# A change to a kernel

A Trainium2 kernel in raw Bass. Each change is traced through the code before it is run; then its result is given, and at the end why.

## The inputs

From the reference program:

~~~python
kernel_name = 'mk_decoder_postln_d2_seqx_r4_07c817'
~~~

The reference program's inputs, by name, type and shape:

~~~text
x: float32 [16, 256, 256]
ctx_1024: float32 [16, 256, 256]
L0_attn_wq: float32 [256, 64]
L0_attn_bq: float32 [64]
L0_attn_wqc: float32 [64, 128]
L0_attn_bqc: float32 [128]
L0_attn_wqr: float32 [256, 128]
L0_attn_bqr: float32 [128]
L0_attn_wkv: float32 [256, 64]
L0_attn_bkv: float32 [64]
L0_attn_wkr: float32 [256, 128]
L0_attn_bkr: float32 [128]
L0_attn_wkc: float32 [64, 128]
L0_attn_bkc: float32 [128]
L0_attn_wv: float32 [64, 256]
L0_attn_bv: float32 [256]
L0_attn_wo: float32 [256, 256]
L0_attn_bo: float32 [256]
L0_xattn_wq: float32 [256, 256]
L0_xattn_wk: float32 [256, 256]
L0_xattn_wv: float32 [256, 256]
L0_xattn_wo: float32 [256, 256]
L0_ffn_w_gate: float32 [1024, 256]
L0_ffn_w_up: float32 [1024, 256]
L0_ffn_w_down: float32 [256, 1024]
L1_attn_norm_scale: float32 [256]
L1_attn_in_w: float32 [512, 256]
L1_attn_in_b: float32 [512]
L1_attn_dw_w: float32 [256, 1, 3]
L1_attn_dw_b: float32 [256]
L1_attn_pw_w: float32 [256, 256]
L1_attn_pw_b: float32 [256]
L1_attn_f_win: float32 [64, 256]
L1_attn_f_wout: float32 [256, 64]
L1_attn_f_logA: float32 [64]
L1_attn_f_B: float32 [64]
L1_attn_f_C: float32 [64]
L1_attn_f_logdt: float32 []
L1_attn_b_win: float32 [64, 256]
L1_attn_b_wout: float32 [256, 64]
L1_attn_b_logA: float32 [64]
L1_attn_b_B: float32 [64]
L1_attn_b_C: float32 [64]
L1_attn_b_logdt: float32 []
L1_attn_out_w: float32 [256, 256]
L1_attn_out_b: float32 [256]
L1_xattn_W_q: float32 [256, 256]
L1_xattn_b_q: float32 [256]
L1_xattn_W_k: float32 [256, 256]
L1_xattn_b_k: float32 [256]
L1_xattn_W_v: float32 [256, 256]
L1_xattn_b_v: float32 [256]
L1_ffn_w1_w: float32 [1024, 256]
L1_ffn_w1_s: float32 [1024]
L1_ffn_w2_w: float32 [1024, 256]
L1_ffn_w2_s: float32 [1024]
L1_ffn_h1_w: float32 [1024, 1024]
L1_ffn_h1_s: float32 [1024]
L1_ffn_h2_w: float32 [1024, 1024]
L1_ffn_h2_s: float32 [1024]
L1_ffn_w3_w: float32 [256, 1024]
L1_ffn_w3_s: float32 [256]
~~~

## The kernel

This version passes the check below. Parts that the changes do not touch are left out, as marked.

~~~python
from contextlib import ExitStack
import numpy as np
import concourse.bass as bass
from concourse import mybir
P = 128
B, S, D = 16, 256, 256
TT = S // P
DT = D // P
H, HD = 16, 16
PAIRS = H // 2
SLOT = P // 2
QUAD = SLOT // HD
GROUPS, GH = 8, 2
CHAINS = 2
CB = 8 // CHAINS
STEPS = B // CHAINS
LATENT = 64
INNER = 1024
IT = INNER // P
STATES = 64
BANK = 512
# ... lines 22 to 29 left out
AX = mybir.AxisListType
def f32(ap):
    return ap.bitcast(F32)
def product(nc, out, left, right, start, stop, whole=None, **kw):
# ... lines 34 to 39 left out
        last = nc.tensor.matmul(out, l, r, start=start and n == 0, stop=stop and n == len(passes) - 1, **kw)
    return last
def halves(pair, *index):
    return pair[0][index], pair[1][index]
# ... lines 44 to 49 left out
def constants():
    ident = np.eye(P, dtype=np.float32)
# ... lines 52 to 59 left out
    for t in range(4):
        for e in range(2):
            for d in range(HD):
                row = 32 * t + HD * e + d
                for v, parts in enumerate(((0, 1), (2,), (0, 2), (1,))):
                    for part in parts:
                        stack[row, v, t, SLOT * e + HD * part + d] = 1.0
# ... lines 67 to 73 stand in the diff
def split_weights(nc, core, name, jobs, lo_used=None):
    with ExitStack() as mem:
        def sb(name_of, shape, dt=F32):
            return mem.enter_context(nc.sbuf_tensor(f"{name}_{name_of}", shape, dt))
        raw = [sb(f"raw{n}", hi.shape) for n, (_, hi, _) in enumerate(jobs)]
        units = [(n, c) for n, (_, hi, _) in enumerate(jobs) for c in range(hi.shape[1])]
        loaded = [core.semaphore(f"{name}_loaded{u}") for u in range(len(units))]
        hi_done, lo_done = core.semaphore(f"{name}_hi_done"), core.semaphore(f"{name}_lo_done")
        if lo_used is not None:
            found, ones, count = sb("found", [P, len(units)]), sb("ones", [P, 1]), sb("count", [1, 1])
            summed, found_ready, counted = (core.semaphore(f"{name}_{n}") for n in ("summed", "found_ready", "counted"))
        with nc.Block() as block:
            @block.sync
            def _(sp):
                for u, (n, c) in enumerate(units):
                    sp.dma_start(raw[n][:, c], jobs[n][0][:, c]).then_inc(loaded[u], 16)
            @block.scalar
            def _(act):
                def sum_lo(u):
                    n, c = units[u]
                    act.wait_ge(lo_done, u + 1)
                    nc.scalar.activation(raw[n][:, c], f32(jobs[n][2][:, c]), ACT.Abs, accum_out=found[:, u:u + 1]).then_inc(summed, 1)
                for u, (n, c) in enumerate(units):
                    act.wait_ge(loaded[u], 16)
                    nc.scalar.copy(jobs[n][1][:, c], raw[n][:, c]).then_inc(hi_done, 1)
# ... lines 99 to 103 left out
            def _(dve):
                for u, (n, c) in enumerate(units):
                    dve.wait_ge(hi_done, u + 1)
                    nc.vector.tensor_sub(jobs[n][2][:, c], raw[n][:, c], f32(jobs[n][1][:, c])).then_inc(lo_done, 1)
# ... lines 108 to 115 left out
            if lo_used is not None:
                @block.tensor
                def _(pe):
                    pe.wait_ge(found_ready, 1)
                    nc.tensor.matmul(core.ps[0:1, 0, 0:len(units)], ones[:], found[:], start=True, stop=True).then_inc(counted, 1)
# ... lines 121 to 126 left out
class Core:
    def semaphore(self, name):
        self.stage_semaphores.append(self.nc.alloc_semaphore(name=name))
        return self.stage_semaphores[-1]
# ... lines 131 to 139 left out
        last = nc.vector.bn_aggr(core.moments[:, t, :], core.stats[:, t, :])
# ... lines 141 to 147 left out
        last = nc.vector.tensor_scalar(outs[t], core.rows[:, t, :], core.moments[:, t, 0:1],
                                       core.rstd[:, t:t + 1], ALU.subtract, ALU.mult)
# ... lines 150 to 154 left out
def rstd_steps(nc, core, pool, mean_ready, rstd_ready, j, tiles, with_offset=False):
# ... lines 156 to 160 left out
    last = nc.gpsimd.tensor_tensor(core.rstd[:, 0:tiles], core.shifted[:, 0:tiles], core.minus_half[:, 0:tiles], ALU.pow)
    if with_offset:
        pool.drain()
        last = nc.gpsimd.tensor_tensor(core.offset[:, 0:tiles], core.minus_mean[:, 0:tiles], core.rstd[:, 0:tiles], ALU.mult)
    last.then_inc(rstd_ready, 1)
def tile_of(core, i, t):
    return core.X[:, i, t * D:(t + 1) * D]
def head_attention(nc, core, w, ctx_dram, first):
    tag = "latent" if first else "cross"
    ps, ident, ident16, masks = core.ps, core.ident, core.ident16, core.masks
    with ExitStack() as mem:
        def sb(name, shape, dt=F32):
            return mem.enter_context(nc.sbuf_tensor(f"{tag}_{name}", shape, dt))
        def sem(name):
            return core.semaphore(f"{tag}_{name}")
        def pair(name, shape):
            return sb(name + "_hi", shape, F32R), sb(name + "_lo", shape, F32R)
# ... lines 178 to 225 left out
            weights_in, hi_done = sem("weights_in"), sem("hi_done")
            with nc.Block() as block:
                @block.sync
                def _(sp):
                    for dst, src in loads:
                        sp.dma_start(dst, src).then_inc(weights_in, 16)
                @block.scalar
                def _(act):
                    act.wait_ge(weights_in, 16 * len(loads))
                    for hi, lo, src in splits:
                        nc.scalar.copy(hi, src).then_inc(hi_done, 1)
                    nc.scalar.copy(pick[:], raw_pick[:])
# ... lines 238 to 248 left out
        xT = chained(pair, "xT", [P, DT, S])
        qk = chained(pair, "qk", [P, 2, 2, S])
        stacked = chained(sb, "stacked", [P, PAIRS, 2, S], F32R)
        values = chained(sb, "values", [P, TT, H, P])
        part_max = chained(sb, "part_max", [P, GROUPS, 3 * GH])
        neg_max = chained(sb, "neg_max", [P, TT, H])
        max_parts = chained(sb, "max_parts", [P, TT, 2 * H], F32R)
        maxT = chained(sb, "maxT", [2 * H, S], F32R)
        probs = chained(sb, "probs", [P, 2, GH * (S + P)])
# ... lines 258 to 260 left out
        mixedT = [(hi[:, 0], lo[:, 0]) for hi, lo in qk]
# ... lines 262 to 271 left out
        ctx_in = [sem(f"ctx_in{e}") for e in range(CHAINS)]
        x_copied, x_biased, rows_added = sem("x_copied"), sem("x_biased"), sem("rows_added")
        xT_raw, xT_hi, xT_ready = sem("xT_raw"), sem("xT_hi"), sem("xT_ready")
        cT_hi, cT_ready = sem("cT_hi"), sem("cT_ready")
        latent_raw, latent_act, latent_ready = sem("latent_raw"), sem("latent_act"), sem("latent_ready")
        rope_raw, rope_biased, rope_done = sem("rope_raw"), sem("rope_biased"), sem("rope_done")
        content_raw, values_raw, values_ready = sem("content_raw"), sem("values_raw"), sem("values_ready")
        qk_act, k_act, qk_ready = sem("qk_act"), sem("k_act"), sem("qk_ready")
        stack_raw, stacked_in = sem("stack_raw"), sem("stacked_in")
        scored, max_taken = sem("scored"), sem("max_taken")
        max_split, maxT_raw, maxT_ready = sem("max_split"), sem("maxT_raw"), sem("maxT_ready")
        shifted, exped, weighed = sem("shifted"), sem("exped"), sem("weighed")
        normed, mixedT_hi, mixedT_ready = sem("normed"), sem("mixedT_hi"), sem("mixedT_ready")
        projected, mean_ready, rstd_ready = sem("projected"), sem("mean_ready"), sem("rstd_ready")
        ALL = slice(None)
        def bank(e, b, width=S):
            return ps[:, CB * e + b, :].rearrange("p (a s) -> p a s", s=width)
        XT_BANK, VAL_BANK, LAT_BANK, ROPE_BANK = 0, 1, 2, 3
# ... lines 290 to 301 left out
        with nc.Block() as block:
# ... lines 303 to 412 left out
                def query_scores(e, g, j):
                    if g >= 2:
                        pe.wait_ge(max_taken, nth(j, e, g - 2, GROUPS))
                    score_group(e, g, 2 * (g % 2), 0).then_inc(scored, 1)
                def turn_maxima(e, j):
                    pe.wait_ge(max_split, nth(j, e))
                    for t in range(TT):
                        last = nc.tensor.transpose(ps[0:2 * H, CB * e + MAXT_BANK, t * P:(t + 1) * P], f32(max_parts[e][:, t, :]), ident[:])
                    last.then_inc(maxT_raw, 1)
# ... lines 422 to 486 left out
                def split_context(e, j):
                    act.wait_ge(ctx_in[e], 16 * j + 16)
                    nc.scalar.copy(cT[e][0][:], c_in[e][:]).then_inc(cT_hi, 1)
# ... lines 490 to 503 left out
                def mixed_hi(e, c, j):
                    act.wait_ge(normed, nth(j, e, 2 * c + 1, H // QUAD))
                    nc.scalar.copy(mixedT[e][0][:, c], mixedT_f[e][:, c]).then_inc(mixedT_hi, 1)
# ... lines 507 to 568 left out
            def _(dve):
                def split_context(e, j):
                    dve.wait_ge(cT_hi, nth(j, e))
                    nc.vector.tensor_sub(cT[e][1][:], c_in[e][:], f32(cT[e][0][:])).then_inc(cT_ready, 1)
# ... lines 573 to 599 left out
                def mixed_lo(e, c, j):
                    dve.wait_ge(mixedT_hi, nth(j, e, c, DT))
                    nc.vector.tensor_sub(mixedT[e][1][:, c], mixedT_f[e][:, c], f32(mixedT[e][0][:, c])).then_inc(mixedT_ready, 1)
# ... lines 603 to 703 left out
                if first:
                    turn_by_rope(0, 0)
                    turn_by_rope(1, 0)
                for e in chains:
# ... lines 708 to 713 stand in the diff
    TILES = B * TT
    with ExitStack() as mem:
        def sb(name, shape, dt=F32):
            return mem.enter_context(nc.sbuf_tensor(f"quant_{name}", shape, dt))
        def sem(name):
            return core.semaphore(f"quant_{name}")
        gate_w, up_w, down_w = sb("gate_w", [P, DT, INNER], BF16), sb("up_w", [P, DT, INNER], BF16), sb("down_w", [P, IT, D], BF16)
        raw = sb("raw", [P, 6, INNER])
        flat = [t[:].rearrange("p c n -> p (c n)") for t in (gate_w, up_w, down_w)]
        sums, ones = sb("sums", [P, 6]), sb("ones", [P, P])
        w_sum, w_scale, w_out, inv_scale = (sb(n, [P, 3]) for n in ("w_sum", "w_scale", "w_out", "inv_scale"))
# ... lines 725 to 733 left out
        x_measured, x_rounded, x_turned, xT_ready, in_scaled = (sem(n) for n in ("x_measured", "x_rounded", "x_turned", "xT_ready", "in_scaled"))
        gate_raw, up_raw, gated, hidden_ready, h_measured, h_rounded = (sem(n) for n in ("gate_raw", "up_raw", "gated", "hidden_ready", "h_measured", "h_rounded"))
        h_turned, hT_ready, down_raw, row_added = (sem(n) for n in ("h_turned", "hT_ready", "down_raw", "row_added"))
        mean_ready, rstd_ready, normalized = (sem(n) for n in ("mean_ready", "rstd_ready", "normalized"))
# ... lines 738 to 742 left out
        with nc.Block() as block:
            @block.sync
            def _(sp):
                for u in range(6):
                    source = weights[u // 2].rearrange("p c n -> p (c n)")
                    sp.dma_start(raw[:, u, :], source[:, (u % 2) * INNER:(u % 2 + 1) * INNER]).then_inc(raw_in[u], 16)
            @block.tensor
            def _(pe):
                def turn_state(i):
# ... lines 752 to 811 left out
                def normalize(i, e):
                    act.wait_ge(rstd_ready, i + 1)
                    for t in range(TT):
                        n = TT * e + t
                        nc.scalar.activation(tile_of(core, i, t), core.rows[:, n, :], ACT.Identity, scale=core.rstd[:, n:n + 1], bias=core.offset[:, n:n + 1])
# ... lines 817 to 946 left out
    ps = core.ps
    RMS_EPS, SMALL_A = 1e-6, 1e-6
    with ExitStack() as mem:
        def sb(name, shape, dt=F32):
            return mem.enter_context(nc.sbuf_tensor(f"ssm_{name}", shape, dt))
        def sem(name):
            return core.semaphore(f"ssm_{name}")
        def pair(name, shape):
            return sb(name + "_hi", shape, F32R), sb(name + "_lo", shape, F32R)
# ... lines 956 to 969 left out
        normed = sb("normed", [P, CHAINS * TT, D])
        xT, conv_p, mixed, gated_p = (chained(pair, n, [P, DT, S]) for n in ("xT", "conv_p", "mixed", "gated_p"))
# ... lines 972 to 977 left out
        xT_raw, xT_hi, xT_ready, x_raw, z_raw, x_padded, gate_ready = (sem(n) for n in (
            "xT_raw", "xT_hi", "xT_ready", "x_raw", "z_raw", "x_padded", "gate_ready"))
# ... lines 980 to 982 left out
        gated_done, gated_hi, gated_ready, out_raw, rows_added, mean_ready, rstd_ready = (sem(n) for n in (
            "gated_done", "gated_hi", "gated_ready", "out_raw", "rows_added", "mean_ready", "rstd_ready"))
# ... lines 985 to 989 left out
        half = (slice(0, STATES), slice(STATES, P))
# ... lines 991 to 999 left out
            def _(sp):
                for dst, src in loads:
                    sp.dma_start(dst, src).then_inc(params_in, 16)
# ... lines 1003 to 1232 left out
    ps = core.ps
    scale = D ** -0.5
    with ExitStack() as mem:
        def sb(name, shape, dt=F32):
            return mem.enter_context(nc.sbuf_tensor(f"full_{name}", shape, dt))
        def sem(name):
            return core.semaphore(f"full_{name}")
        def pair(name, shape):
            return sb(name + "_hi", shape, F32R), sb(name + "_lo", shape, F32R)
        w_q, w_k, w_v = (pair(n, [P, DT, D]) for n in ("w_q", "w_k", "w_v"))
# ... lines 1243 to 1247 left out
        c_in = chained(sb, "c_in", [P, DT, S])
        xT, cT, q, k = (chained(pair, n, [P, DT, S]) for n in ("xT", "cT", "q", "k"))
        v_f, v = chained(sb, "v_f", [P, TT, D]), chained(pair, "v", [P, TT, D])
        neg_max, bias, sums, inv_sum = (chained(sb, n, [P, TT]) for n in ("neg_max", "bias", "sums", "inv_sum"))
        probs, probsT = chained(sb, "probs", [P, TT, S]), chained(pair, "probsT", [P, TT, S])
        biases_in, x_copied = sem("biases_in"), sem("x_copied")
        ctx_in = [sem(f"ctx_in{e}") for e in chains]
        xT_raw, xT_hi, xT_ready, cT_hi, cT_ready = (sem(n) for n in ("xT_raw", "xT_hi", "xT_ready", "cT_hi", "cT_ready"))
        q_raw, k_raw, v_raw, q_hi, k_hi, q_ready, k_ready, v_biased, v_hi, v_ready = (sem(n) for n in (
            "q_raw", "k_raw", "v_raw", "q_hi", "k_hi", "q_ready", "k_ready", "v_biased", "v_hi", "v_ready"))
        scored, bias_ready, exped, pT_raw, pT_hi, pT_ready, out_raw, rows_added, mean_ready, rstd_ready = (sem(n) for n in (
            "scored", "bias_ready", "exped", "pT_raw", "pT_hi", "pT_ready", "out_raw", "rows_added", "mean_ready", "rstd_ready"))
# ... lines 1260 to 1332 left out
                def split_context(j):
                    for e in chains:
                        act.wait_ge(ctx_in[e], 16 * j + 16)
                        nc.scalar.copy(cT[e][0][:], c_in[e][:]).then_inc(cT_hi, 1)
# ... lines 1337 to 1369 left out
            def _(pool):
                with pool.Fori(0, STEPS) as j:
                    rstd_steps(nc, core, pool, mean_ready, rstd_ready, j, CHAINS * TT)
                    pool.drain()
            @block.vector
            def _(dve):
                def split_context(j):
                    for e in chains:
                        dve.wait_ge(cT_hi, nth(j, e))
                        nc.vector.tensor_sub(cT[e][1][:], c_in[e][:], f32(cT[e][0][:])).then_inc(cT_ready, 1)
# ... lines 1380 to 1430 left out
def feed_forward(nc, core, w):
    ps = core.ps
    CH = 2 * S
    CHUNKS, CT = B * S // CH, CH // P
    LAST = CHUNKS - 1
    ALL = slice(None)
# ... lines 1437 to 1442 left out
        for tiles in ((0, 1), *((o,) for o in range(2, IT))):
# ... lines 1444 to 1453 left out
        def sb(name, shape, dt=F32):
            return mem.enter_context(nc.sbuf_tensor(f"ffn_a_{name}", shape, dt))
        def sem(name):
            return core.semaphore(f"ffn_a_{name}")
        def pair(name, shape):
            return sb(name + "_hi", shape, F32R), sb(name + "_lo", shape, F32R)
# ... lines 1460 to 1464 left out
        xT = pair("xT", [P, DT, CH])
# ... lines 1466 to 1468 left out
        scales_in, x_copied, x_turned, xT_hi, xT_ready = sem("scales_in"), sem("x_copied"), sem("x_turned"), sem("xT_hi"), sem("xT_ready")
# ... lines 1470 to 1580 left out
    with ExitStack() as mem:
        def sb(name, shape, dt=F32):
            return mem.enter_context(nc.sbuf_tensor(f"ffn_b_{name}", shape, dt))
        def sem(name):
            return core.semaphore(f"ffn_b_{name}")
        def pair(name, shape):
            return sb(name + "_hi", shape, F32R), sb(name + "_lo", shape, F32R)
# ... lines 1588 to 1599 left out
        down_raw, mean_ready, rstd_ready = (sem(n) for n in ("down_raw", "mean_ready", "rstd_ready"))
        H2_BANK, Y_BANK = 0, 4
        with nc.Block() as block:
# ... lines 1603 to 1655 left out
            def _(pool):
                with pool.Fori(0, CHUNKS) as j:
                    rstd_steps(nc, core, pool, mean_ready, rstd_ready, j, CT)
                    pool.drain()
            @block.vector
            def _(dve):
# ... lines 1662 to 1665 left out
                def chunk_steps(j, last_chunk):
# ... lines 1667 to 1674 left out
                    for b in range(CT // TT):
                        tiles = slice(TT * b, TT * (b + 1))
# ... lines 1677 to 1687 left out
def decoder(nc, a, out):
    with ExitStack() as sems, ExitStack() as mem:
        core = Core()
        core.nc, core.stage_semaphores = nc, []
        core.X = mem.enter_context(nc.sbuf_tensor("state", [P, B, TT * D], F32))
        core.ps = mem.enter_context(nc.psum_tensor("ps", [P, 8, BANK], F32))
        def small(name, shape, dt=F32):
            return mem.enter_context(nc.sbuf_tensor(name, shape, dt))
# ... lines 1696 to 1701 left out
        core.x_in = sems.enter_context(nc.semaphore("x_in"))
        core.X_IN = 16 * B
        const_in = sems.enter_context(nc.semaphore("const_in"))
        with nc.Block() as block:
            @block.sync
            def _(sp):
                sp.dma_start(core.ident[:], a["c_ident"]).then_inc(const_in, 16)
                sp.dma_start(core.mask_f[:, 0, :], a["c_mask"][0]).then_inc(const_in, 16)
                sp.dma_start(core.mask_f[:, 1, :], a["c_mask"][1]).then_inc(const_in, 16)
                for b in range(B):
                    sp.dma_start(core.X[:, b, :].rearrange("p (t d) -> p t d", d=D), a["x"][b].rearrange("(t p) d -> p t d", p=P)).then_inc(core.x_in, 16)
            @block.vector
            def _(dve):
                nc.vector.memset(core.eps[:], LN_EPS)
                nc.vector.memset(core.zeros[:], 0.0)
                nc.vector.memset(core.minus_half[:], -0.5)
                dve.wait_ge(const_in, 48)
                nc.vector.tensor_copy(core.ident16[:], core.ident[:])
                for n in range(2):
# ... lines 1721 to 1727 stand in the diff
        state_space(nc, core, {k[8:]: v for k, v in a.items() if k.startswith("L1_attn")})
        core.end_stage()
        full_attention(nc, core, {k[9:]: v for k, v in a.items() if k.startswith("L1_xattn")}, a["ctx_1024"])
        core.end_stage()
        feed_forward(nc, core, {k[7:]: v for k, v in a.items() if k.startswith("L1_ffn")})
        core.end_stage()
        out_done = sems.enter_context(nc.semaphore("out_done"))
        with nc.Block() as block:
            @block.sync
            def _(sp):
                for b in range(B):
                    sp.dma_start(out[b].rearrange("(t p) d -> p t d", p=P), core.X[:, b, :].rearrange("p (t d) -> p t d", d=D)).then_inc(out_done, 16)
                sp.wait_ge(out_done, 16 * B)
INPUTS = 'x ctx_1024 L0_attn_wq L0_attn_bq L0_attn_wqc L0_attn_bqc L0_attn_wqr L0_attn_bqr L0_attn_wkv L0_attn_bkv L0_attn_wkr L0_attn_bkr L0_attn_wkc L0_attn_bkc L0_attn_wv L0_attn_bv L0_attn_wo L0_attn_bo L0_xattn_wq L0_xattn_wk L0_xattn_wv L0_xattn_wo L0_ffn_w_gate L0_ffn_w_up L0_ffn_w_down L1_attn_norm_scale L1_attn_in_w L1_attn_in_b L1_attn_dw_w L1_attn_dw_b L1_attn_pw_w L1_attn_pw_b L1_attn_f_win L1_attn_f_wout L1_attn_f_logA L1_attn_f_B L1_attn_f_C L1_attn_f_logdt L1_attn_b_win L1_attn_b_wout L1_attn_b_logA L1_attn_b_B L1_attn_b_C L1_attn_b_logdt L1_attn_out_w L1_attn_out_b L1_xattn_W_q L1_xattn_b_q L1_xattn_W_k L1_xattn_b_k L1_xattn_W_v L1_xattn_b_v L1_ffn_w1_w L1_ffn_w1_s L1_ffn_w2_w L1_ffn_w2_s L1_ffn_h1_w L1_ffn_h1_s L1_ffn_h2_w L1_ffn_h2_s L1_ffn_w3_w L1_ffn_w3_s'.split()
TURNED = """L0_xattn_wq L0_xattn_wk L0_xattn_wv L0_xattn_wo L0_ffn_w_gate L0_ffn_w_up L0_ffn_w_down
L1_attn_in_w L1_attn_pw_w L1_attn_f_win L1_attn_b_win L1_attn_out_w L1_xattn_W_q L1_xattn_W_k L1_xattn_W_v
# ... lines 1744 to 1751 stand in the diff
        return value.T.reshape(-1, P, value.shape[0]).transpose(1, 0, 2)
    if name in COLUMNS:
        return value.reshape(-1, P).T
    if name == "L1_attn_dw_w":
        return value.reshape(DT, P, -1).transpose(1, 0, 2)
# ... lines 1757 to 1761 left out
def kernel(**inputs):
# ... lines 1763 to 1766 left out
    for name, value in [(n, inputs[n]) for n in INPUTS] + list(constants().items()):
        value = np.ascontiguousarray(laid_out(name, value))
# ... lines 1769 to 1773 left out
~~~

## The check

Each version is built for the chip and then run in the instruction-level simulator with its race detector on. The run must end, and the outputs must be finite and agree with the reference within bounds. A version can fail by a data race, a semaphore race, a deadlock, NaN or inf, wrong values, a read of memory that it has not written, or a refusal by the build. The simulator fills memory that was never written with NaN and refuses most reads of bytes that still belong to an earlier tile. The race detector takes semaphore waits and drains, with what follows from them, as order. Queue order serves between TensorE's matmuls and transposes, except in the row-tile case below; on another engine it does not order a compute instruction's write after an earlier compute instruction's read, whatever the distance. It also counts as data races, when nothing orders them, two engines on one PSUM bank and 32-partition quadrant, reads included; two matmuls from different row tiles of one tiling mode into one bank and quadrant; and two Pool instructions in which different Q7 cores both read or both write the same 16 partitions, the cores being counted from each operand's start partition. A wait on an engine's compute instruction covers its earlier compute instructions. Most reads of SBUF or PSUM bytes last written under another tensor's name are refused, padding included.

## Change 1, to the kernel above

~~~diff
--- before.py
+++ after.py
@@ -67,7 +67,12 @@
     pick = np.zeros((2 * H, H, P), np.float32)
     for h in range(H):
         pick[h, h] = pick[H + h, h] = 1.0
+    ones = np.zeros((2, 2, 8, PAIRS, 2, S), np.float32)
+    for p in range(PAIRS):
+        for a in range(2):
+            ones[p // 4, :, 2 * (p % 4) + a, p, a] = 1.0
     return {
+        "c_ones": ones.reshape(2 * H, PAIRS, 2, S),
         "c_ident": ident, "c_mask": mask, "c_rope": rope.astype(np.float32),
         "c_stack": stack.reshape(P, 16 * P), "c_pick": pick.reshape(2 * H, H * P),
     }
@@ -708,6 +713,482 @@
                     values_projected(e, 0)
                     heads_lo(e, 0)
                 over_pairs(dve, pair_steps)
+def piped_attention(nc, core, w, ctx_dram):
+    ps, ident, ident16, masks = core.ps, core.ident, core.ident16, core.masks
+    scale = HD ** -0.5
+    QUADS = H // 4
+    HALF = PAIRS // 2
+    ROWS = 3 * HD
+    with ExitStack() as mem:
+        def sb(name, shape, dt=F32):
+            return mem.enter_context(nc.sbuf_tensor(f"cross_{name}", shape, dt))
+        def sem(name):
+            return core.semaphore(f"cross_{name}")
+        def pair(name, shape):
+            return sb(name + "_hi", shape, F32R), sb(name + "_lo", shape, F32R)
+        w_q, w_k, w_v, w_out = (pair(n, [P, DT, D]) for n in ("w_q", "w_k", "w_v", "w_out"))
+        queries = [sb(f"queries{n}", [P, PAIRS, S], F32R) for n in range(3)]
+        keys = [sb(f"keys{n}", [P, PAIRS, 2, S], F32R) for n in range(3)]
+        values = [sb(f"values{n}", [P, TT, H, 2 * HD]) for n in range(3)]
+        split_in = nc.dram_tensor("cross_split", [2, 2, 2, 2, P, S], F32, kind="Internal").ap()
+        ones_rows = nc.dram_tensor("cross_ones", [2 * H, PAIRS, 2, S], F32, kind="Internal").ap()
+        weights_in, hi_done, ones_staged, ones_in, cleared = (sem(n) for n in ("weights_in", "hi_done", "ones_staged", "ones_in", "cleared"))
+        with ExitStack() as staging:
+            jobs = []
+            for name, part in (("wq", w_q), ("wk", w_k), ("wv", w_v), ("wo", w_out)):
+                raw = staging.enter_context(nc.sbuf_tensor(f"cross_raw_{name}", [P, DT, D], F32))
+                jobs.append((w[name], raw, part))
+            with nc.Block() as block:
+                @block.sync
+                def _(sp):
+                    for src, raw, _ in jobs:
+                        sp.dma_start(raw[:], src).then_inc(weights_in, 16)
+                    sp.dma_start(ones_rows, w["c_ones"]).then_inc(ones_staged, 16)
+                    sp.wait_ge(ones_staged, 16)
+                    sp.wait_ge(cleared, 6)
+                    for n in range(3):
+                        sp.dma_start(f32(keys[n][2 * ROWS:P].rearrange("p a b s -> p (a b s)")), ones_rows.rearrange("p a b s -> p (a b s)")).then_inc(ones_in, 16)
+                    sp.wait_ge(ones_in, 48)
+                @block.scalar
+                def _(act):
+                    act.wait_ge(weights_in, 16 * len(jobs))
+                    for _, raw, (hi, _) in jobs:
+                        nc.scalar.copy(hi[:], raw[:]).then_inc(hi_done, 1)
+                @block.vector
+                def _(dve):
+                    for n in range(3):
+                        nc.vector.memset(f32(queries[n][:]), 0.0).then_inc(cleared, 1)
+                    nc.vector.memset(f32(keys[0][:]), 0.0).then_inc(cleared, 1)
+                    dve.wait_ge(weights_in, 16 * len(jobs))
+                    for n, (_, raw, (hi, lo)) in enumerate(jobs):
+                        dve.wait_ge(hi_done, n + 1)
+                        nc.vector.tensor_sub(lo[:], raw[:], f32(hi[:]))
+                @block.gpsimd
+                def _(pool):
+                    for n in (1, 2):
+                        nc.gpsimd.memset(f32(keys[n][:]), 0.0).then_inc(cleared, 1)
+                    for n in range(3):
+                        nc.gpsimd.memset(values[n][:], 1.0)
+        xT, cT, qk, mixedT = pair("xT", [P, DT, S]), pair("cT", [P, DT, S]), pair("qk", [P, 2, 2, S]), pair("mixedT", [P, DT, S])
+        probs = sb("probs", [P, 2, 3, BANK])
+        neg_max = sb("neg_max", [P, 2, TT, 8])
+        max_parts = sb("max_parts", [P, 2, TT, 2, 8], F32R)
+        maxT = sb("maxT", [2 * 8, 2, S], F32R)
+        mixed, inv_sum = sb("mixed", [P, TT, H, HD]), sb("inv_sum", [P, TT, H])
+        mixed_raw = core.x_plus
+        c_in = [core.x_now[:, TT * n:TT * (n + 1), :] for n in range(2)]
+        ctx_in = [sem(f"ctx_in{n}") for n in range(2)]
+        written = [sem(f"written{n}") for n in range(2)]
+        stacked_in = [sem(f"stacked_in{n}") for n in range(2)]
+        max_in = [sem(f"max_in{n}") for n in range(2)]
+        xT_raw, xT_hi, xT_ready, cT_ready = sem("xT_raw"), sem("xT_hi"), sem("xT_ready"), sem("cT_ready")
+        q_raw, q_hi, k_raw, k_hi, qk_ready = sem("q_raw"), sem("q_hi"), sem("k_raw"), sem("k_hi"), sem("qk_ready")
+        values_raw, values_ready = sem("values_raw"), sem("values_ready")
+        scored, max_taken, max_split, turned, ring_used = sem("scored"), sem("max_taken"), sem("max_split"), sem("turned"), sem("ring_used")
+        shifted, weighed, evacuated = sem("shifted"), sem("weighed"), sem("evacuated")
+        out_turned, normed, mixedT_raw, mixedT_hi, mixedT_ready = sem("out_turned"), sem("normed"), sem("mixedT_raw"), sem("mixedT_hi"), sem("mixedT_ready")
+        projected, rows_added, mean_ready, rstd_ready = sem("projected"), sem("rows_added"), sem("mean_ready"), sem("rstd_ready")
+        ALL = slice(None)
+        FIRST_RING, SECOND_RING, OUT_BANK, M0, M1 = 0, 2, 4, 6, 7
+        SLOTS = range(-3, B + 2)
+        def live(i):
+            return 0 <= i < B
+        ring = {}
+        for s in SLOTS:
+            for g in range(QUADS):
+                for step in ("A", "turn", "B", "C"):
+                    if step == "turn":
+                        i, half = (s, 1) if g == 0 else (s + 1, 0)
+                        if g in (0, 2) and live(i):
+                            ring["turn", i, half] = len(ring)
+                    elif live(s):
+                        ring[step, s, g] = len(ring)
+        def halved(b):
+            return ps[:, b, :].rearrange("p (a s) -> p a s", s=S)
+        def quarters(b):
+            return ps[:, b, :].rearrange("p (a s) -> p a s", s=P)
+        with nc.Block() as block:
+            @block.sync
+            def _(sp):
+                def load_context(i):
+                    if i >= 2:
+                        sp.wait_ge(cT_ready, i - 1)
+                    sp.dma_start(c_in[i % 2], ctx_dram[i]).then_inc(ctx_in[i % 2], 16)
+                def write_parts(i):
+                    sp.wait_ge(qk_ready, 2 * i + 2)
+                    for n in range(2):
+                        sp.dma_start(split_in[i % 2, :, :, n].rearrange("k a p s -> p (k a) s"), f32(qk[n][:].rearrange("p k a s -> p (k a) s"))).then_inc(written[i % 2], 16)
+                def read_parts(i):
+                    sp.wait_ge(written[i % 2], 32 * (i // 2) + 32)
+                    if i >= 3:
+                        sp.wait_ge(shifted, 12 * (i - 2))
+                    for a in range(2):
+                        base = ROWS * a
+                        both = [split_in[i % 2, k, a].rearrange("n (d q) s -> (n d) q s", d=HD) for k in range(2)]
+                        for dst, src in ((queries[i % 3][base:base + 2 * HD], both[0]), (queries[i % 3][base + 2 * HD:base + ROWS], both[0][0:HD]),
+                                         (keys[i % 3][base:base + HD, :, a, :], both[1][0:HD]), (keys[i % 3][base + HD:base + ROWS, :, a, :], both[1])):
+                            sp.dma_start(f32(dst), src).then_inc(stacked_in[i % 2], 16)
+                def spread_maxima(i, half):
+                    sp.wait_ge(ring_used, ring["turn", i, half] + 1)
+                    first = 2 * ROWS + 2 * 8 * half
+                    dst = queries[i % 3][first:first + 2 * 8, HALF * half:HALF * (half + 1), :]
+                    sp.dma_start(f32(dst), f32(maxT[:, half:half + 1, :]).to_broadcast([2 * 8, HALF, S])).then_inc(max_in[half], 16)
+                load_context(0)
+                load_context(1)
+                for s in SLOTS:
+                    if live(s + 2):
+                        write_parts(s + 2)
+                    if live(s):
+                        spread_maxima(s, 1)
+                    if live(s + 2):
+                        read_parts(s + 2)
+                    if 2 <= s + 4 < B:
+                        load_context(s + 4)
+                    if live(s + 1):
+                        spread_maxima(s + 1, 0)
+            @block.tensor
+            def _(pe):
+                def query_scores(i, g, step):
+                    n = 12 * i + 3 * g + "ABC".index(step)
+                    if n >= 2:
+                        pe.wait_ge(max_taken, n - 1)
+                    if g == 0 and step == "A":
+                        pe.wait_ge(stacked_in[i % 2], 128 * (i // 2) + 128)
+                    b = FIRST_RING + n % 2
+                    q, k = queries[i % 3], keys[i % 3]
+                    if step == "C":
+                        nc.tensor.matmul(quarters(b), ident16[:], masks[:, 0], start=True, stop=False, skip_group_check=True)
+                        for a in range(2):
+                            p = 2 * g + a
+                            last = nc.tensor.matmul(quarters(b)[:, 2 * a:2 * a + 2, :], q[0:2 * ROWS, p, 0:P], k[0:2 * ROWS, p, :, 0:P], start=False, stop=True, skip_group_check=True)
+                    else:
+                        p = 2 * g + "AB".index(step)
+                        nc.tensor.matmul(halved(b)[:, :, P:S], ident16[:], masks[:, 0, 0:2], start=True, stop=False, skip_group_check=True)
+                        last = nc.tensor.matmul(halved(b), q[0:2 * ROWS, p, P:S], k[0:2 * ROWS, p], start=False, stop=True, skip_group_check=True)
+                    last.then_inc(scored, 1)
+                def key_scores(i, g, step):
+                    n = ring[step, i, g]
+                    if n >= 2:
+                        pe.wait_ge(ring_used, n - 1)
+                    if step == "A" and g in (0, 2):
+                        pe.wait_ge(max_in[g // 2], 16 * i + 16)
+                    b = SECOND_RING + n % 2
+                    q, k = queries[i % 3], keys[i % 3]
+                    if step == "C":
+                        nc.tensor.matmul(quarters(b), ident16[:], masks[:, 1], start=True, stop=False, skip_group_check=True)
+                        for m in range(4):
+                            p, a = 2 * g + m // 2, m % 2
+                            last = nc.tensor.matmul(quarters(b)[:, m, :], k[:, p, a, P:S], q[:, p, P:S], start=False, stop=True, skip_group_check=True)
+                    else:
+                        p = 2 * g + "AB".index(step)
+                        nc.tensor.matmul(halved(b)[:, :, 0:P], ident16[:], masks[:, 1, 0:2], start=True, stop=False, skip_group_check=True)
+                        for a in range(2):
+                            last = nc.tensor.matmul(halved(b)[:, a, :], k[:, p, a, 0:P], q[:, p, :], start=False, stop=True, skip_group_check=True)
+                    last.then_inc(shifted, 1)
+                def turn_maxima(i, half):
+                    n = ring["turn", i, half]
+                    if n >= 2:
+                        pe.wait_ge(ring_used, n - 1)
+                    pe.wait_ge(max_split, 2 * i + half + 1)
+                    for t in range(TT):
+                        last = nc.tensor.transpose(ps[0:2 * 8, SECOND_RING + n % 2, t * P:(t + 1) * P], f32(max_parts[:, half, t].rearrange("p n h -> p (n h)")), ident[:])
+                    last.then_inc(turned, 1)
+                def weigh(i, g):
+                    q = QUADS * i + g
+                    pe.wait_ge(ring_used, ring["C", i, g] + 1)
+                    if g == 0:
+                        pe.wait_ge(values_ready, i + 1)
+                    if q >= 2:
+                        pe.wait_ge(evacuated, q - 1)
+                    for kt in range(TT):
+                        for m in range(4):
+                            out = ps[2 * HD * m:2 * HD * (m + 1), OUT_BANK + q % 2, 0:S]
+                            v = values[i % 3][:, kt, 4 * g + m, :]
+                            if kt == 0:
+                                nc.tensor.matmul(out, v, probs[:, q % 2, m // 2, S * (m % 2):S * (m % 2 + 1)], start=True, stop=False, skip_group_check=True)
+                            else:
+                                last = nc.tensor.matmul(out[:, P:S], v, probs[:, q % 2, 2, P * m:P * (m + 1)], start=False, stop=True, skip_group_check=True)
+                    last.then_inc(weighed, 1)
+                def turn_state(i):
+                    if i >= 1:
+                        pe.wait_ge(values_ready, i)
+                    for c in range(DT):
+                        for t in range(TT):
+                            last = nc.tensor.transpose(halved(M1)[:, c, t * P:(t + 1) * P], core.X[:, i, t * D + c * P:t * D + (c + 1) * P], ident[:])
+                    last.then_inc(xT_raw, 1)
+                def project_queries(i):
+                    pe.wait_ge(xT_ready, i + 1)
+                    for m in range(2):
+                        for c in range(DT):
+                            last = product(nc, halved(M1)[:, m, :], halves(w_q, ALL, c, slice(m * P, (m + 1) * P)), halves(xT, ALL, c), c == 0, c == DT - 1)
+                    last.then_inc(q_raw, 1)
+                def project_keys(i):
+                    pe.wait_ge(cT_ready, i + 1)
+                    pe.wait_ge(qk_ready, 2 * i + 1)
+                    for m in range(2):
+                        for c in range(DT):
+                            last = product(nc, halved(M1)[:, m, :], halves(w_k, ALL, c, slice(m * P, (m + 1) * P)), halves(cT, ALL, c), c == 0, c == DT - 1)
+                    last.then_inc(k_raw, 1)
+                def project_values(i):
+                    pe.wait_ge(qk_ready, 2 * i + 2)
+                    for t in range(TT):
+                        for c in range(DT):
+                            last = product(nc, halved(M1)[:, t, :], halves(cT, ALL, c, slice(t * P, (t + 1) * P)), halves(w_v, ALL, c), c == 0, c == DT - 1)
+                    last.then_inc(values_raw, 1)
+                def turn_out(i, t):
+                    if t == 0:
+                        pe.wait_ge(evacuated, QUADS * i + QUADS)
+                        if i >= 1:
+                            pe.wait_ge(rows_added, i)
+                    else:
+                        pe.wait_ge(normed, TT * i + t)
+                    for g in range(QUADS):
+                        last = nc.tensor.transpose(quarters(M0)[:, g, :], mixed_raw[:, g, t * P:(t + 1) * P], ident[:])
+                    last.then_inc(out_turned, 1)
+                def turn_mixed(i):
+                    pe.wait_ge(normed, TT * i + TT)
+                    for c in range(DT):
+                        for t in range(TT):
+                            last = nc.tensor.transpose(halved(M0)[:, c, t * P:(t + 1) * P], mixed[:, t].rearrange("p h d -> p (h d)")[:, c * P:(c + 1) * P], ident[:])
+                    last.then_inc(mixedT_raw, 1)
+                def project_mixed(i):
+                    pe.wait_ge(mixedT_ready, i + 1)
+                    for t in range(TT):
+                        for c in range(DT):
+                            last = product(nc, halved(M0)[:, t, :], halves(mixedT, ALL, c, slice(t * P, (t + 1) * P)), halves(w_out, ALL, c), c == 0, c == DT - 1)
+                    last.then_inc(projected, 1)
+                def scores(s, g, step):
+                    if live(s + 1):
+                        query_scores(s + 1, g, step)
+                    if live(s):
+                        key_scores(s, g, step)
+                for s in SLOTS:
+                    scores(s, 0, "A")
+                    if live(s):
+                        turn_maxima(s, 1)
+                    if live(s - 2):
+                        project_mixed(s - 2)
+                    scores(s, 0, "B")
+                    if live(s + 2):
+                        project_values(s + 2)
+                    scores(s, 0, "C")
+                    if live(s - 1):
+                        weigh(s - 1, 3)
+                    scores(s, 1, "A")
+                    if live(s + 3):
+                        turn_state(s + 3)
+                    scores(s, 1, "B")
+                    if live(s - 1):
+                        turn_out(s - 1, 0)
+                    scores(s, 1, "C")
+                    if live(s):
+                        weigh(s, 0)
+                    scores(s, 2, "A")
+                    if live(s + 1):
+                        turn_maxima(s + 1, 0)
+                    if live(s - 1):
+                        turn_out(s - 1, 1)
+                    scores(s, 2, "B")
+                    if live(s + 3):
+                        project_queries(s + 3)
+                    scores(s, 2, "C")
+                    if live(s):
+                        weigh(s, 1)
+                    scores(s, 3, "A")
+                    if live(s - 1):
+                        turn_mixed(s - 1)
+                    scores(s, 3, "B")
+                    if live(s + 3):
+                        project_keys(s + 3)
+                    scores(s, 3, "C")
+                    if live(s):
+                        weigh(s, 2)
+            @block.scalar
+            def _(act):
+                def exponentials(i, g, step):
+                    q = QUADS * i + g
+                    act.wait_ge(shifted, 12 * i + 3 * g + "ABC".index(step) + 1)
+                    if step == "A" and q >= 2:
+                        act.wait_ge(weighed, q - 1)
+                    nc.scalar.activation(probs[:, q % 2, "ABC".index(step), :], ps[:, SECOND_RING + ring[step, i, g] % 2, :], ACT.Exp, scale=scale).then_inc(ring_used, 1)
+                def copy_maxima(i, half):
+                    act.wait_ge(turned, 2 * i + half + 1)
+                    if i >= 1:
+                        act.wait_ge(max_in[half], 16 * i)
+                    nc.scalar.copy(maxT[:, half, :], ps[0:2 * 8, SECOND_RING + ring["turn", i, half] % 2, 0:S]).then_inc(ring_used, 1)
+                def evacuate(i, g):
+                    q = QUADS * i + g
+                    act.wait_ge(weighed, q + 1)
+                    if i >= 1:
+                        act.wait_ge(out_turned, TT * i)
+                    nc.scalar.copy(mixed_raw[:, g, :], ps[:, OUT_BANK + q % 2, 0:S]).then_inc(evacuated, 1)
+                def state_hi(i):
+                    act.wait_ge(xT_raw, i + 1)
+                    nc.scalar.copy(xT[0][:], halved(M1)).then_inc(xT_hi, 1)
+                def projected_hi(i, n, raw, done):
+                    act.wait_ge(raw, i + 1)
+                    if i >= 1:
+                        act.wait_ge(written[(i - 1) % 2], 32 * ((i - 1) // 2) + 32)
+                    nc.scalar.copy(qk[0][:, n], halved(M1)).then_inc(done, 1)
+                def mixed_hi(i):
+                    act.wait_ge(mixedT_raw, i + 1)
+                    nc.scalar.copy(mixedT[0][:], halved(M0)).then_inc(mixedT_hi, 1)
+                def normalize(i):
+                    act.wait_ge(rstd_ready, i + 1)
+                    for t in range(TT):
+                        n = TT * (i % 2) + t
+                        nc.scalar.activation(tile_of(core, i, t), core.rows[:, n, :], ACT.Identity, scale=core.rstd[:, n:n + 1], bias=core.offset[:, n:n + 1])
+                for s in SLOTS:
+                    if live(s):
+                        exponentials(s, 0, "A")
+                        copy_maxima(s, 1)
+                        exponentials(s, 0, "B")
+                    if live(s - 1):
+                        evacuate(s - 1, 2)
+                    if live(s):
+                        exponentials(s, 0, "C")
+                        exponentials(s, 1, "A")
+                    if live(s - 1):
+                        evacuate(s - 1, 3)
+                    if live(s + 3):
+                        state_hi(s + 3)
+                    if live(s):
+                        exponentials(s, 1, "B")
+                        exponentials(s, 1, "C")
+                        exponentials(s, 2, "A")
+                    if live(s + 1):
+                        copy_maxima(s + 1, 0)
+                    if live(s):
+                        exponentials(s, 2, "B")
+                        evacuate(s, 0)
+                    if live(s + 3):
+                        projected_hi(s + 3, 0, q_raw, q_hi)
+                    if live(s):
+                        exponentials(s, 2, "C")
+                        exponentials(s, 3, "A")
+                        evacuate(s, 1)
+                    if live(s - 1):
+                        mixed_hi(s - 1)
+                    if live(s):
+                        exponentials(s, 3, "B")
+                    if live(s + 3):
+                        projected_hi(s + 3, 1, k_raw, k_hi)
+                    if live(s):
+                        exponentials(s, 3, "C")
+                    if live(s - 2):
+                        normalize(s - 2)
+            @block.gpsimd
+            def _(pool):
+                def split_context(i):
+                    pool.wait_ge(ctx_in[i % 2], 16 * (i // 2) + 16)
+                    if i >= 1:
+                        pool.wait_ge(values_raw, i)
+                    source = c_in[i % 2]
+                    nc.gpsimd.tensor_copy(cT[0][:], source)
+                    pool.drain()
+                    nc.gpsimd.tensor_tensor(cT[1][:], source, f32(cT[0][:]), ALU.subtract).then_inc(cT_ready, 1)
+                def row_statistics(i):
+                    tiles = slice(TT * (i % 2), TT * (i % 2 + 1))
+                    pool.wait_ge(mean_ready, i + 1)
+                    nc.gpsimd.tensor_tensor(core.shifted[:, tiles], core.moments[:, tiles, 1], core.eps[:, tiles], ALU.add)
+                    nc.gpsimd.tensor_tensor(core.minus_mean[:, tiles], core.zeros[:, tiles], core.moments[:, tiles, 0], ALU.subtract)
+                    pool.drain()
+                    nc.gpsimd.tensor_tensor(core.rstd[:, tiles], core.shifted[:, tiles], core.minus_half[:, tiles], ALU.pow)
+                    pool.drain()
+                    nc.gpsimd.tensor_tensor(core.offset[:, tiles], core.minus_mean[:, tiles], core.rstd[:, tiles], ALU.mult).then_inc(rstd_ready, 1)
+                for s in SLOTS:
+                    if live(s - 2):
+                        row_statistics(s - 2)
+                    if live(s + 3):
+                        split_context(s + 3)
+            @block.vector
+            def _(dve):
+                def maxima(i, g, step):
+                    n = 12 * i + 3 * g + "ABC".index(step)
+                    dve.wait_ge(scored, n + 1)
+                    half, first = g // 2, 4 * (g % 2)
+                    if step == "C":
+                        out, scores = neg_max[:, half, 0, first:first + 4], quarters(FIRST_RING + n % 2)
+                    else:
+                        first += 2 * "AB".index(step)
+                        out, scores = neg_max[:, half, 1, first:first + 2], halved(FIRST_RING + n % 2)
+                    nc.vector.tensor_reduce(out, scores, AX.X, ALU.max, negate=True).then_inc(max_taken, 1)
+                def split_maxima(i, half):
+                    dve.drain()
+                    if i >= 1:
+                        dve.wait_ge(turned, 2 * i + half - 1)
+                    nc.vector.tensor_copy(max_parts[:, half, :, 0], neg_max[:, half])
+                    dve.drain()
+                    nc.vector.tensor_sub(max_parts[:, half, :, 1], neg_max[:, half], f32(max_parts[:, half, :, 0])).then_inc(max_split, 1)
+                def state_lo(i):
+                    dve.wait_ge(xT_hi, i + 1)
+                    nc.vector.tensor_sub(xT[1][:], halved(M1), f32(xT[0][:])).then_inc(xT_ready, 1)
+                def projected_lo(i, n, done):
+                    dve.wait_ge(done, i + 1)
+                    nc.vector.tensor_sub(qk[1][:, n], halved(M1), f32(qk[0][:, n])).then_inc(qk_ready, 1)
+                def copy_values(i):
+                    dve.wait_ge(values_raw, i + 1)
+                    nc.vector.tensor_copy(values[i % 3][:, :, :, 0:HD], halved(M1).rearrange("p t (h d) -> p t h d", d=HD)).then_inc(values_ready, 1)
+                def normalize_out(i, t):
+                    dve.wait_ge(out_turned, TT * i + t + 1)
+                    out = ps[:, M0, :].rearrange("p (h d) -> p h d", d=2 * HD)
+                    nc.vector.reciprocal(inv_sum[:, t], out[:, :, HD])
+                    dve.drain()
+                    nc.vector.tensor_mul(mixed[:, t], out[:, :, 0:HD], inv_sum[:, t].unsqueeze(2).to_broadcast([P, H, HD])).then_inc(normed, 1)
+                def mixed_lo(i):
+                    dve.wait_ge(mixedT_hi, i + 1)
+                    nc.vector.tensor_sub(mixedT[1][:], halved(M0), f32(mixedT[0][:])).then_inc(mixedT_ready, 1)
+                def add_rows(i):
+                    tiles = slice(TT * (i % 2), TT * (i % 2 + 1))
+                    dve.wait_ge(projected, i + 1)
+                    nc.vector.tensor_add(core.rows[:, tiles], halved(M0), core.X[:, i, :].rearrange("p (t d) -> p t d", d=D)).then_inc(rows_added, 1)
+                    dve.drain()
+                    for n in range(TT * (i % 2), TT * (i % 2 + 1)):
+                        nc.vector.bn_stats(core.stats[:, n, :], core.rows[:, n, :])
+                    dve.drain()
+                    for n in range(TT * (i % 2), TT * (i % 2 + 1)):
+                        last = nc.vector.bn_aggr(core.moments[:, n, :], core.stats[:, n, :])
+                    last.then_inc(mean_ready, 1)
+                for s in SLOTS:
+                    if live(s + 1):
+                        maxima(s + 1, 0, "A")
+                    if live(s - 2):
+                        add_rows(s - 2)
+                    if live(s + 1):
+                        maxima(s + 1, 0, "B")
+                    if live(s + 2):
+                        copy_values(s + 2)
+                    if live(s + 1):
+                        maxima(s + 1, 0, "C")
+                        maxima(s + 1, 1, "A")
+                    if live(s + 3):
+                        state_lo(s + 3)
+                    if live(s + 1):
+                        maxima(s + 1, 1, "B")
+                    if live(s - 1):
+                        normalize_out(s - 1, 0)
+                    if live(s + 1):
+                        maxima(s + 1, 1, "C")
+                        split_maxima(s + 1, 0)
+                        maxima(s + 1, 2, "A")
+                    if live(s - 1):
+                        normalize_out(s - 1, 1)
+                    if live(s + 1):
+                        maxima(s + 1, 2, "B")
+                    if live(s + 3):
+                        projected_lo(s + 3, 0, q_hi)
+                    if live(s + 1):
+                        maxima(s + 1, 2, "C")
+                        maxima(s + 1, 3, "A")
+                    if live(s - 1):
+                        mixed_lo(s - 1)
+                    if live(s + 1):
+                        maxima(s + 1, 3, "B")
+                    if live(s + 3):
+                        projected_lo(s + 3, 1, k_hi)
+                    if live(s + 1):
+                        maxima(s + 1, 3, "C")
+                        split_maxima(s + 1, 1)
 def quantized_feed_forward(nc, core, w_gate, w_up, w_down):
     ps = core.ps
     weights = (w_gate, w_up, w_down)
@@ -1721,7 +2202,7 @@
                     nc.vector.tensor_copy(core.masks[:, n], core.mask_f[:, n:n + 1, :].to_broadcast([P, 4, P]))
         head_attention(nc, core, {k[8:]: v for k, v in a.items() if k.startswith("L0_attn")} | {k: v for k, v in a.items() if k.startswith("c_")}, None, True)
         core.end_stage()
-        head_attention(nc, core, {k[9:]: v for k, v in a.items() if k.startswith("L0_xattn")} | {k: v for k, v in a.items() if k.startswith("c_")}, a["ctx_1024"], False)
+        piped_attention(nc, core, {k[9:]: v for k, v in a.items() if k.startswith("L0_xattn")} | {k: v for k, v in a.items() if k.startswith("c_")}, a["ctx_1024"])
         core.end_stage()
         quantized_feed_forward(nc, core, a["L0_ffn_w_gate"], a["L0_ffn_w_up"], a["L0_ffn_w_down"])
         core.end_stage()
@@ -1744,8 +2225,16 @@
 L1_ffn_w1_w L1_ffn_w2_w L1_ffn_h1_w L1_ffn_h2_w L1_ffn_w3_w""".split()
 COLUMNS = """L1_attn_norm_scale L1_attn_in_b L1_attn_dw_b L1_attn_pw_b L1_xattn_b_q L1_xattn_b_k
 L1_ffn_w1_s L1_ffn_w2_s L1_ffn_h1_s L1_ffn_h2_s""".split()
+SPREAD = np.array([(8 * c + h) * HD + d for c in range(2) for d in range(HD) for h in range(8)])
+GROUPED = np.array([(8 * (n % 2) + 2 * g + n // 2) * HD + d for g in range(4) for n in range(4) for d in range(HD)])
 def laid_out(name, value):
     value = np.asarray(value)
+    if name in ("L0_xattn_wq", "L0_xattn_wk"):
+        value = value[SPREAD]
+    if name == "L0_xattn_wv":
+        value = value[GROUPED]
+    if name == "L0_xattn_wo":
+        value = value[:, GROUPED]
     if name == "ctx_1024":
         return value.transpose(0, 2, 1).reshape(B, DT, P, S).transpose(0, 2, 1, 3)
     if name in TURNED:
~~~

### Trace

**Step 1. The hunks.**
- `constants` gains `c_ones`, shape [32, 8, 2, 256].
- `piped_attention` is new: its own SBUF tensors (`queries`, `keys` and `values` in three slots), DRAM `cross_split` and `cross_ones`, PSUM banks 0 to 7 (rings 0/1 and 2/3, output 4/5, M0 = 6, M1 = 7), many semaphores, and five engine programs over `SLOTS` -3..17.
- `decoder` calls it for L0_xattn in place of `head_attention`.
- `laid_out` permutes wq, wk, wv and wo by `SPREAD` and `GROUPED`.

**Step 2. Constants and layouts.** Do pair, head and row agree? `SPREAD` puts head 8c+h, dim d at column 128c + 8d + h. `"n (d q) s -> (n d) q s"` then gives 32 rows (hi, lo) by 8 heads. Strides merge, since n steps P·S and 16 steps of d make 16·8·S = P·S. Query rows are hi, lo, hi; key rows are hi, hi, lo: three proper cross products. `GROUPED` gives head 8(m%2)+2g+m//2, which matches `probs` A/B at `m // 2`, `m % 2`. Rows 96..127 hold the maxima: row 16·half+8·part+2(p%4)+a, as in `c_ones`. The layouts agree.

**Step 3. Set-up block.** Are all bytes written before the ones DMA? `cleared` gets 3 from queries, 1 from `keys[0]` and 2 from Pool, so `sp.wait_ge(cleared, 6)` needs all of them. The ones load ends at 48 on `ones_in`. `values` is set to 1.0, so column HD yields the row sum. The memsets of `queries` and `keys` are closed by those waits.

**Step 4. DMA round trip.** Per item, `read_parts` issues 8 copies, 128 counts, which PE waits for as `128 * (i // 2) + 128`. May `write_parts(2)` overwrite `split_in[0]` while item 0 is still being read? It waits `qk_ready` 6, which follows `project_keys(2)` in slot -1, after `query_scores(0, 0, "A")` has waited for `stacked_in[0]` 128. Ordered. The overwrite of `queries[i % 3]` waits `shifted` 12(i-2), which is all key scores through item i-3. Ordered. `qk` reuse is held by `projected_hi`'s wait on `written`, and `load_context(i)` by `cT_ready` i-1.

**Step 5. Score rings.** The `ring` table orders A, turn, B, C. ACT in slot s runs `exponentials(s,0,"A")`, `copy_maxima(s,1)`, B, C, and later `exponentials(s,2,"A")`, `copy_maxima(s+1,0)`, the same order. PE reuses a bank after `ring_used` n-1, which is use n-2 evacuated. `query_scores` waits `max_taken` n-1 likewise. Each bank starts with a mask matmul, `start=True`, that clears the bank's bits; the Trainium skill's PSUM page says clear bits make later matmuls overwrite, so the columns the mask misses are right too.

**Step 6. Bank M1.** `turn_state(i)` waits `values_ready` i. Queries wait `xT_ready`, keys `qk_ready` 2i+1, values `qk_ready` 2i+2. ACT reads before DVE through `xT_hi`, `q_hi`, `k_hi`. No two engines meet there.

**Step 7. The three slots of `values`.** Who still reads slot i%3 when `copy_values(i)` writes it? The writer is
`dve.wait_ge(values_raw, i + 1)` then `tensor_copy(values[i % 3][:, :, :, 0:HD], ...)`.
The reader is `v = values[i % 3][:, kt, 4 * g + m, :]` in `weigh`.
PE order in slot s is: `scores(s, 0, "B")`, `project_values(s + 2)`, `scores(s, 0, "C")`, `weigh(s - 1, 3)`.
Now (s+2)%3 = (s-1)%3, so both touch one slot.

First trip with both live, s = 1: `project_values(3)` raises `values_raw` to 4; later on PE come the C scores and `weigh(0, 3)`, which reads `values[0]` for heads 12..15, all columns. `copy_values(3)` writes `values[0]`, columns 0..15 of all 16 heads, once `values_raw` is 4. That count comes before `weigh(0, 3)` in PE order, so it covers nothing of it.

**Step 8. Does another DVE wait cover it?** In slot 1, before `copy_values(3)`, DVE runs `maxima(2,0,"A")` (`scored` 25) and `maxima(2,0,"B")` (`scored` 26). `add_rows(-1)` is not live. Both score counts are raised by PE before `project_values(3)`. Nothing on DVE waits for `weighed`, `evacuated` or anything after `weigh(0, 3)` by then; the earliest later link is `normalize_out(0, 0)`, through `out_turned`, further down the DVE program. In the other direction, `weigh(0, 3)` waits `ring_used` for `("C", 0, 3)`, `evacuated` 2 and, only at g == 0, `values_ready`. None of these follows `copy_values(3)`. The pair is unordered both ways.

Middle trip, s = 7: `weigh(6, 3)` reads `values[0]`, `copy_values(9)` writes `values[0]`. Last, s = 13: `weigh(12, 3)` against `copy_values(15)`, both slot 0. So the overlap repeats thirteen times, and heads 12..15 may also take item i+3's values.

**Step 9. Could something stop the run first?** Deadlock: `evacuate(s,0)` needs `out_turned` 2s, raised by `turn_out(s-1, 1)` before `scores(s,2,"B")`, and it sits after `exponentials(s,2,"B")` on ACT. `turn_out(s-1,0)` needs `evacuate(s-1,3)`, which only needs `weigh(s-1,3)`. `write_parts(s+2)` needs keys of slot s-1. No cycle appears through slot 1.
Operands: Pool reads and writes SBUF only; each DVE subtraction has one PSUM input; `weigh` writes four 32-partition quadrants from one row tile, which is legal. New tensors total about 135 KiB with 32 KiB of state; the remaining shared tensors are left out.

**Step 10. Remaining reuse.** `rows`, `moments`, `rstd`: `add_rows(i)` follows `projected`, hence `mixed_hi(i)` on ACT in slot i+1, after `normalize(i-2)` in slot i. `probs` reuse waits `weighed` q-1. `neg_max` rewrites have a DVE drain between. `mixed_raw` waits `out_turned`. `maxT` waits `max_in`. These close.

**Step 11. Weighing.** One fault stands: DVE's `copy_values(s + 2)` against PE's `weigh(s - 1, 3)` on `values[(s + 2) % 3]`, a write with no order to an earlier item's read, present on any schedule from slot 1. Wrong values would be its consequence, but a race detector should report the unordered accesses first. The forecast is a data race.

Verdict before the run: it fails with a data race (chance of passing: 4 in 100).

### Result

The version failed with a data race.

~~~text
RaceCondition: Single-core race (core 0)
WRITE(cross_values0) without proper synchronization with prior op READ(cross_values0) which is PE instruction #4151, but this WRITE is only synchronized with PE instructions through #4142.
Prior Instruction I-2887 :  PE Matmult wait:S[cross_evacuated]>=2 out=[dt.float32@ps_set+2560:[[4096, 32], [1, 256]]] in=[dt.float32@cross_probs_set+1536:[[3072, 128], [1, 256]], dt.float32@cross_values0_set+384:[[1024, 128], [1, 32]]] start_tensor_calc=True stop_tensor_calc=False tile_size=(128, 32) tile_position=(0, 0) 
Current Instruction I-7275 : DVE TensorCopy wait:S[cross_values_raw]>=4 out=[dt.float32@cross_values0_set:[[1024, 128], [32, 32], [1, 16]]] in=[dt.float32@ps_set+3584:[[4096, 128], [1, 512]]]  update:S[cross_values_ready]++1
~~~

## Trying a fix

Steps 7 and 8 found this: the DVE TensorCopy waiting `cross_values_raw` >= 4 is `copy_values(3)`, and the PE Matmult on `cross_values0` is `weigh(0, 3)`. PE is covered through #4142, the read is #4151. DVE needs a wait on `weighed` for item i-3.

~~~diff
--- before.py
+++ after.py
@@ -1129,4 +1129,6 @@
                 def copy_values(i):
                     dve.wait_ge(values_raw, i + 1)
+                    if i >= 3:
+                        dve.wait_ge(weighed, QUADS * (i - 2))
                     nc.vector.tensor_copy(values[i % 3][:, :, :, 0:HD], halved(M1).rearrange("p t (h d) -> p t h d", d=HD)).then_inc(values_ready, 1)
                 def normalize_out(i, t):
~~~

`weighed` reaches `QUADS * (i - 2)` exactly when `weigh(i - 3, 3)` ends, so every reader of the slot is covered. A deadlock is the new risk: before that weigh PE needs only the A maximum of slot s and ACT's ring evacuations, all ahead of `copy_values(s + 2)`. The other reuses recounted close. Left-out lines and numeric bounds past slot 1 remain the doubt. Chance of passing: 87 in 100.

The patched version passed the check.

The run confirms that the wait on `weighed` closes the race and brings no deadlock; the patched version was not run on a chip. It cures the fault. DVE gives up running `copy_values(i)`, and `maxima(i - 1, 0, "C")` behind it, before or beside `weigh(i - 3, 3)`; the next maximum already waits for a score that PE issues after that weigh. The forecast's "PE needs only the A maximum" is false: PE also waits `max_split`, `stacked_in`, `max_in`, `mixedT_ready`, `qk_ready` and `evacuated` there, all supplied by instructions that stand earlier.

## Why change 1 failed

A slot may be rewritten only after its last reader. By the check's stated rule, a wait on an engine's compute instruction covers its earlier compute instructions, and it covers nothing issued later; `values_raw` therefore says nothing of a later `weigh`. Before the change the stage ran `head_attention`, whose `values` is `chained`, without the three slots; its ordering lines are left out.

The fault could show on a chip as well: the Trainium skill's architecture page says engines synchronize only through semaphores, so positions 12..15 of `values`, which `GROUPED` fills with heads 6, 14, 7 and 15, could be weighed for item 0 with item 3's values (not run).

The trace in hindsight. The forecast was right. Step 7 decided it, with the right pair, slot and count; step 8's search for another wait reaches the right conclusion.

Steps 7 and 8 call what `weigh(0, 3)` reads "heads 12..15", which is false: 12..15 are positions in `values`, and by the formula of step 2 they hold heads 6, 14, 7 and 15. The bytes and the race are the same.

Step 8, "the earliest later link is `normalize_out(0, 0)`", is false: `maxima(2, 1, "A")` waits `scored` 28, raised after `weigh(0, 3)` on PE, and it stands earlier on DVE, though still after `copy_values(3)`.

Step 9, "which only needs `weigh(s-1,3)`", is false: `evacuate` also waits `out_turned` at `TT * i`, met a slot earlier. Its "each DVE subtraction has one PSUM input" is false too: the one in `split_maxima` has none.

Step 5's "Each bank starts with a mask matmul" is false for the `turn` uses of the second ring: they write transposes with no mask, and `turn_maxima(0, 0)` is the first use of bank 2.

Step 9's total counts printed tensors only; whether they fit beside the left-out shared tensors could not be told from the code. The run of the patched version settles that the tensors fit and that the failing version's PE order, which it keeps, does not deadlock with the added wait.

To carry over. When a kernel becomes a software pipeline with slots chosen by `i % 3`, find each slot's last reader on every engine that reads it, and check that the next writer of that slot is ordered after it, for instance by a wait for a count raised by that reader or, where both are compute instructions, by an instruction issued after it on the same engine, or by a chain of waits that starts from such a count.
